# Tidying of the semaphore declarations, the wait in the input-transpose helper and the formatting of the output projection in the fused Mamba2, MLP and FFN kernel

A Trainium2 kernel in raw Bass, reviewed for correctness before it was run.

## The reference

~~~python
import numpy as np
import jax
import jax.numpy as jnp
def _softmax(x, axis=-1):
    return jax.nn.softmax(x, axis=axis)
def _gelu(x):
    return jax.nn.gelu(x, approximate=True)
def _silu(x):
    return jax.nn.silu(x)
def _sigmoid(x):
    return jax.nn.sigmoid(x)
def _layernorm(x, axis=-1, eps=1e-05):
    m = jnp.mean(x, axis=axis, keepdims=True)
    v = jnp.var(x, axis=axis, keepdims=True)
    return (x - m) / jnp.sqrt(v + eps)
def _scatter_add(tgt, idx, src, axis=0):
    return tgt.at[idx].add(src)
def _segment_sum(src, seg, n):
    return jax.ops.segment_sum(src, seg, n)
kernel_name = 'mk_seq_postln_d1_jaxref_r8_e4ae38'
def setup_inputs(seed: int=0):
    np.random.seed(seed)
    _w = jnp.asarray
    def _L0_attn_setup():
        import jax, jax.numpy as jnp
        import numpy as np
        D_MODEL = 512
        D_XB = 128
        D_INNER = 512
        HEADDIM = 128
        DSTATE = 128
        NHEADS = D_INNER // HEADDIM
        DCONV = 4
        INTER = 1792
        EPS = 1e-05
        CHUNK = 128
        def rmsnorm(x, w):
            return x * jax.lax.rsqrt(jnp.mean(x * x, axis=-1, keepdims=True) + EPS) * w
        def silu(x):
            return x * jax.nn.sigmoid(x)
        def mamba2(x, w_in, conv_w, conv_b, A_log, D, dt_bias, w_out):
            B, L, _ = x.shape
            H, P, N = (NHEADS, HEADDIM, DSTATE)
            G = D_XB // P
            rep = H // G
            zxbcdt = x @ w_in.T
            z, xs, Bs, Cs, dt = jnp.split(zxbcdt, [D_INNER, D_INNER + D_XB, D_INNER + 2 * D_XB, 2 * D_INNER + 2 * D_XB], axis=-1)
            xBC = jnp.concatenate([xs, Bs, Cs], axis=-1)
            conv = jax.lax.conv_general_dilated(xBC.transpose(0, 2, 1), conv_w[:, None, :], (1,), [(DCONV - 1, 0)], feature_group_count=conv_w.shape[0])
            xBC = silu(conv.transpose(0, 2, 1) + conv_b)
            xs, Bs, Cs = jnp.split(xBC, [D_XB, 2 * D_XB], axis=-1)
            dt = jax.nn.softplus(dt + dt_bias)
            A = -jnp.exp(A_log)
            xh = jnp.repeat(xs.reshape(B, L, G, P), rep, axis=2)
            Bh = jnp.repeat(Bs.reshape(B, L, G, N), rep, axis=2)
            Ch = Cs.reshape(B, L, H, N)
            c, Q = (L // CHUNK, CHUNK)
            a = (dt * A).reshape(B, c, Q, H).transpose(0, 1, 3, 2)
            dtc = dt.reshape(B, c, Q, H).transpose(0, 1, 3, 2)
            Xc = xh.reshape(B, c, Q, H, P).transpose(0, 1, 3, 2, 4)
            Bc = Bh.reshape(B, c, Q, H, N).transpose(0, 1, 3, 2, 4)
            Cc = Ch.reshape(B, c, Q, H, N).transpose(0, 1, 3, 2, 4)
            cs = jnp.cumsum(a, axis=-1)
            tri = jnp.tril(jnp.ones((Q, Q), bool))
            Ldec = jnp.where(tri, jnp.exp(cs[..., :, None] - cs[..., None, :]), 0.0)
            Xdt = Xc * dtc[..., None]
            att = jnp.einsum('bchqn,bchkn->bchqk', Cc, Bc) * Ldec
            Yd = jnp.einsum('bchqk,bchkp->bchqp', att, Xdt)
            dec_end = jnp.exp(cs[..., -1:] - cs)
            states = jnp.einsum('bchq,bchqn,bchqp->bchpn', dec_end, Bc, Xdt)
            g = jnp.exp(cs[..., -1])
            def step(S, inp):
                gk, st = inp
                return (gk[:, :, None, None] * S + st, S)
            S0 = jnp.zeros((B, H, P, N), x.dtype)
            _, prev = jax.lax.scan(step, S0, (g.transpose(1, 0, 2), states.transpose(1, 0, 2, 3, 4)))
            prev = prev.transpose(1, 0, 2, 3, 4)
            Yo = jnp.einsum('bchqn,bchpn,bchq->bchqp', Cc, prev, jnp.exp(cs))
            Y = (Yd + Yo).transpose(0, 1, 3, 2, 4).reshape(B, L, H, P)
            Y = Y + D[:, None] * xh
            y = Y.reshape(B, L, D_INNER) * silu(z)
            return y @ w_out.T
        key = jax.random.key(seed)
        ks = jax.random.split(key, 10)
        B, L = (2, 256)
        proj_out = 2 * D_INNER + 2 * D_XB + NHEADS
        conv_dim = 2 * D_XB + D_INNER
        return {'hidden_states': jax.random.normal(ks[0], (B, L, D_MODEL), jnp.float32), 'w_in': jax.random.normal(ks[1], (proj_out, D_MODEL), jnp.float32) * 0.02, 'conv_w': jax.random.normal(ks[2], (conv_dim, DCONV), jnp.float32) * 0.1, 'conv_b': jnp.zeros((conv_dim,), jnp.float32), 'A_log': jnp.log(jnp.arange(1, NHEADS + 1, dtype=jnp.float32)), 'D': jnp.ones((NHEADS,), jnp.float32), 'dt_bias': jax.random.normal(ks[3], (NHEADS,), jnp.float32) * 0.1, 'w_out': jax.random.normal(ks[4], (D_MODEL, D_INNER), jnp.float32) * 0.02, 'ln1_w': jnp.ones((D_MODEL,), jnp.float32), 'ln2_w': jnp.ones((D_MODEL,), jnp.float32), 'gate_w': jax.random.normal(ks[5], (INTER, D_MODEL), jnp.float32) * 0.02, 'up_w': jax.random.normal(ks[6], (INTER, D_MODEL), jnp.float32) * 0.02, 'down_w': jax.random.normal(ks[7], (D_MODEL, INTER), jnp.float32) * 0.02}
    _L0_attn_in = _L0_attn_setup()
    def _L0_ffn_setup():
        import jax, jax.numpy as jnp
        import numpy as np
        D = 512
        F = 1376
        B, S = (4, 256)
        key = jax.random.key(seed)
        k_x, k_g, k_u, k_d = jax.random.split(key, 4)
        scale = 0.02
        return {'x': jax.random.normal(k_x, (B, S, D), dtype=jnp.float32), 'W_gate': jax.random.normal(k_g, (F, D), dtype=jnp.float32) * scale, 'W_up': jax.random.normal(k_u, (F, D), dtype=jnp.float32) * scale, 'W_down': jax.random.normal(k_d, (D, F), dtype=jnp.float32) * scale}
    _L0_ffn_in = _L0_ffn_setup()
    _d = {'L0_attn_hidden_states': _L0_attn_in['hidden_states'], 'L0_attn_w_in': _L0_attn_in['w_in'], 'L0_attn_conv_w': _L0_attn_in['conv_w'], 'L0_attn_conv_b': _L0_attn_in['conv_b'], 'L0_attn_A_log': _L0_attn_in['A_log'], 'L0_attn_D': _L0_attn_in['D'], 'L0_attn_dt_bias': _L0_attn_in['dt_bias'], 'L0_attn_w_out': _L0_attn_in['w_out'], 'L0_attn_ln1_w': _L0_attn_in['ln1_w'], 'L0_attn_ln2_w': _L0_attn_in['ln2_w'], 'L0_attn_gate_w': _L0_attn_in['gate_w'], 'L0_attn_up_w': _L0_attn_in['up_w'], 'L0_attn_down_w': _L0_attn_in['down_w'], 'L0_ffn_W_gate': _L0_ffn_in['W_gate'], 'L0_ffn_W_up': _L0_ffn_in['W_up'], 'L0_ffn_W_down': _L0_ffn_in['W_down']}
    _x0 = _d['L0_attn_hidden_states']
    _d['L0_attn_hidden_states'] = jax.random.normal(jax.random.fold_in(jax.random.key(seed), 1), (1, 1024, 512), dtype=_x0.dtype)
    del _x0
    return _d
def reference(L0_attn_hidden_states, L0_attn_w_in, L0_attn_conv_w, L0_attn_conv_b, L0_attn_A_log, L0_attn_D, L0_attn_dt_bias, L0_attn_w_out, L0_attn_ln1_w, L0_attn_ln2_w, L0_attn_gate_w, L0_attn_up_w, L0_attn_down_w, L0_ffn_W_gate, L0_ffn_W_up, L0_ffn_W_down):
    def _L0_attn_ref(hidden_states, w_in, conv_w, conv_b, A_log, D, dt_bias, w_out, ln1_w, ln2_w, gate_w, up_w, down_w):
        import jax, jax.numpy as jnp
        import numpy as np
        D_MODEL = 512
        D_XB = 128
        D_INNER = 512
        HEADDIM = 128
        DSTATE = 128
        NHEADS = D_INNER // HEADDIM
        DCONV = 4
        INTER = 1792
        EPS = 1e-05
        CHUNK = 128
        def rmsnorm(x, w):
            return x * jax.lax.rsqrt(jnp.mean(x * x, axis=-1, keepdims=True) + EPS) * w
        def silu(x):
            return x * jax.nn.sigmoid(x)
        def mamba2(x, w_in, conv_w, conv_b, A_log, D, dt_bias, w_out):
            B, L, _ = x.shape
            H, P, N = (NHEADS, HEADDIM, DSTATE)
            G = D_XB // P
            rep = H // G
            zxbcdt = x @ w_in.T
            z, xs, Bs, Cs, dt = jnp.split(zxbcdt, [D_INNER, D_INNER + D_XB, D_INNER + 2 * D_XB, 2 * D_INNER + 2 * D_XB], axis=-1)
            xBC = jnp.concatenate([xs, Bs, Cs], axis=-1)
            conv = jax.lax.conv_general_dilated(xBC.transpose(0, 2, 1), conv_w[:, None, :], (1,), [(DCONV - 1, 0)], feature_group_count=conv_w.shape[0])
            xBC = silu(conv.transpose(0, 2, 1) + conv_b)
            xs, Bs, Cs = jnp.split(xBC, [D_XB, 2 * D_XB], axis=-1)
            dt = jax.nn.softplus(dt + dt_bias)
            A = -jnp.exp(A_log)
            xh = jnp.repeat(xs.reshape(B, L, G, P), rep, axis=2)
            Bh = jnp.repeat(Bs.reshape(B, L, G, N), rep, axis=2)
            Ch = Cs.reshape(B, L, H, N)
            c, Q = (L // CHUNK, CHUNK)
            a = (dt * A).reshape(B, c, Q, H).transpose(0, 1, 3, 2)
            dtc = dt.reshape(B, c, Q, H).transpose(0, 1, 3, 2)
            Xc = xh.reshape(B, c, Q, H, P).transpose(0, 1, 3, 2, 4)
            Bc = Bh.reshape(B, c, Q, H, N).transpose(0, 1, 3, 2, 4)
            Cc = Ch.reshape(B, c, Q, H, N).transpose(0, 1, 3, 2, 4)
            cs = jnp.cumsum(a, axis=-1)
            tri = jnp.tril(jnp.ones((Q, Q), bool))
            Ldec = jnp.where(tri, jnp.exp(cs[..., :, None] - cs[..., None, :]), 0.0)
            Xdt = Xc * dtc[..., None]
            att = jnp.einsum('bchqn,bchkn->bchqk', Cc, Bc) * Ldec
            Yd = jnp.einsum('bchqk,bchkp->bchqp', att, Xdt)
            dec_end = jnp.exp(cs[..., -1:] - cs)
            states = jnp.einsum('bchq,bchqn,bchqp->bchpn', dec_end, Bc, Xdt)
            g = jnp.exp(cs[..., -1])
            def step(S, inp):
                gk, st = inp
                return (gk[:, :, None, None] * S + st, S)
            S0 = jnp.zeros((B, H, P, N), x.dtype)
            _, prev = jax.lax.scan(step, S0, (g.transpose(1, 0, 2), states.transpose(1, 0, 2, 3, 4)))
            prev = prev.transpose(1, 0, 2, 3, 4)
            Yo = jnp.einsum('bchqn,bchpn,bchq->bchqp', Cc, prev, jnp.exp(cs))
            Y = (Yd + Yo).transpose(0, 1, 3, 2, 4).reshape(B, L, H, P)
            Y = Y + D[:, None] * xh
            y = Y.reshape(B, L, D_INNER) * silu(z)
            return y @ w_out.T
        res = hidden_states
        h = rmsnorm(hidden_states, ln1_w)
        h = res + mamba2(h, w_in, conv_w, conv_b, A_log, D, dt_bias, w_out)
        res = h
        h2 = rmsnorm(h, ln2_w)
        mlp = silu(h2 @ gate_w.T) * (h2 @ up_w.T) @ down_w.T
        return res + mlp
    def _L0_ffn_ref(x, W_gate, W_up, W_down):
        import jax, jax.numpy as jnp
        import numpy as np
        D = 512
        F = 1376
        B, S = (4, 256)
        out_shape = x.shape[:-1] + (W_down.shape[0],)
        xt = x.reshape(-1, x.shape[-1])
        up = xt @ W_up.T
        gate = jax.nn.silu(xt @ W_gate.T)
        y = gate * up @ W_down.T
        return y.reshape(out_shape)
    x = L0_attn_hidden_states
    x = _layernorm(x + _L0_attn_ref(x, L0_attn_w_in, L0_attn_conv_w, L0_attn_conv_b, L0_attn_A_log, L0_attn_D, L0_attn_dt_bias, L0_attn_w_out, L0_attn_ln1_w, L0_attn_ln2_w, L0_attn_gate_w, L0_attn_up_w, L0_attn_down_w), axis=-1)
    x = _layernorm(x + _L0_ffn_ref(x, L0_ffn_W_gate, L0_ffn_W_up, L0_ffn_W_down), axis=-1)
    return x
_drawn_inputs = setup_inputs
def setup_inputs(seed=0):
    import zlib
    import numpy as np
    out = dict(_drawn_inputs(seed))
    spreads = {'L0_attn_conv_b': (0.0, 0.8),
     'L0_attn_D': (1.0, 0.6),
     'L0_attn_ln1_w': (1.0, 0.6),
     'L0_attn_ln2_w': (1.0, 0.6)}
    factors = {'L0_attn_w_in': 8.0,
     'L0_attn_conv_w': 8.0,
     'L0_attn_A_log': 8.0,
     'L0_attn_dt_bias': 8.0,
     'L0_attn_w_out': 7.34,
     'L0_attn_gate_w': 64.0,
     'L0_attn_up_w': 64.0,
     'L0_attn_down_w': 64.0}
    for name, (base, spread) in spreads.items():
        noise = np.random.default_rng([zlib.crc32(name.encode()), seed]).standard_normal(out[name].shape)
        drawn = base * np.exp(spread * noise) if base else spread * noise
        out[name] = jnp.asarray(drawn.astype(out[name].dtype))
    for name, factor in factors.items():
        out[name] = (out[name] * factor).astype(out[name].dtype)
    return out
~~~

## The kernel before

This version passed the check below.

Parts that the change does not touch are left out, as marked.

~~~python
from contextlib import ExitStack
import numpy as np
import concourse.bass as bass
from concourse import mybir
F32 = mybir.dt.float32
F32R = mybir.dt.float32r
ALU = mybir.AluOpType
ACT = mybir.ActivationFunctionType
P = 128
L = 1024
DM = 512
KT = DM // P
H = 4
NCH = L // P
NHALF = 2
CPH = NCH // NHALF
HT = L // NHALF
TAPS = 4
HALO = TAPS - 1
CONV = 6
EPS = 1e-5
NEVER = -1e30
F_MLP, F_FFN = 1792, 1376
T_MLP = F_MLP // P
T_FFN = -(-F_FFN // P)
IN_TILES = [("dt", 0), ("conv", 1), ("conv", 0), ("conv", 2), ("conv", 3), ("conv", 4),
            ("conv", 5), ("z", 0), ("z", 1), ("z", 2), ("z", 3), ("pad", 0)]
IN_PAIRS = len(IN_TILES) // 2
STAGES = [(IN_PAIRS, H, T_MLP, 0), (IN_PAIRS, H, T_MLP, 1),
          (IN_PAIRS + T_MLP, H + T_MLP, T_FFN, 0), (IN_PAIRS + T_MLP, H + T_MLP, T_FFN, 1)]
BASE = [0, T_MLP, 2 * T_MLP, 2 * T_MLP + T_FFN]
STEPS = 2 * (T_MLP + T_FFN)
U0 = NHALF * IN_PAIRS
CONSTS = 5
SOFT_STEPS = 24
BETWEEN = {(-1, 4): 0, (0, 0): 1, (0, 1): 2, (1, 0): 3, (1, 1): 4, (1, 2): 5,
           (2, 0): 6, (2, 1): 7, (2, 2): 8, (2, 3): 9, (2, 4): 10}
BETWEEN_BANK = [0, 0, 0, 0, 1, 0, 0, 1, 0, 1, 0]
CONV_ORDER = [j for kind, j in IN_TILES if kind == "conv"]
IN_COUNT = len(IN_TILES) - 1
WARM_UP = 18
ATANH = [1.0 / (2 * n + 1) for n in range(8)]
def build(nc, x, pairs, downs, conv_w, conv_b, a_log, d_skip, dt_bias, ln1, ln2, out):
    ctx = ExitStack()
    with ctx:
        def sb(name, shape, dt=F32):
            return ctx.enter_context(nc.sbuf_tensor(name, shape, dt))
        def sem(name):
            return ctx.enter_context(nc.semaphore(name))
# ... lines 50 to 54 left out
        xbc = sb("xbc", [P, NHALF, CONV, HT])
        wo_hi = sb("wo_hi", [P, H, DM], F32R)
        wo_lo = sb("wo_lo", [P, H, DM], F32R)
        pair_raw = sb("pair_raw", [P, 2, 2, KT, P])
        pair_hi = sb("pair_hi", [P, 2, 2, KT, P], F32R)
# ... lines 60 to 74 left out
        dtb_b = sb("dtb_b", [P, H])
        neg_a = sb("neg_a", [P, H])
        cw = sb("cw", [P, CONV, TAPS])
        cb = sb("cb", [P, CONV])
        half_neg = sb("half_neg", [P, 1])
        minus_one = sb("minus_one", [P, 1])
        dt_row = sb("dt_row", [P, HT])
        dv = sb("dv", [P, 6, CPH, H])
        dt_c = sb("dt_c", [P, NHALF, CPH, H])
        a_c = sb("a_c", [P, CPH, H])
        a_hl = sb("a_hl", [P, NHALF, CPH, 2, H], F32R)
        bx = sb("bx", [P, 2, 2, P])
        r_hl = sb("r_hl", [P, 2, H, P], F32R)
        decay = sb("decay", [P, H, P])
        carry = sb("carry", [P, H, P])
        carry_last = sb("carry_last", [P, 2, H])
        ce = sb("ce", [P, H, P])
        att = sb("att", [P, 2, H, P])
        to_end = sb("to_end", [P, 2, H])
        xs = sb("xs", [P, 2, H, P])
        state = sb("state", [P, H, P])
        y = sb("y", [P, H, P])
        y_hl = sb("y_hl", [P, 2, 2, H, P], F32R)
        hid = sb("hid", [P, DM])
        normed = sb("normed", [P, 2, DM])
        junk = sb("junk", [P, DM], mybir.dt.bfloat16)
        ssq = sb("ssq", [P, 2, NCH])
        rms = sb("rms", [P, 2, NCH])
        bn = sb("bn", [P, CPH, 6])
        mv = sb("mv", [P, CPH, 2])
        rstd = sb("rstd", [P, CPH])
        shift = sb("shift", [P, CPH])
        gate_s = decay[:, :, :].rearrange("p h q -> p (h q)")
        gated = att[:, 0, :, :].rearrange("p h q -> p (h q)")
        g_hl = [r_hl[:, :, :, :].rearrange("p s h q -> p s (h q)"),
                y_hl[:, 0, :, :, :].rearrange("p s h q -> p s (h q)")]
        bank = [ctx.enter_context(nc.psum_tensor(f"bank{i}", [P, DM], F32)) for i in range(8)]
        B_IN = bank[0:2]
        B_S, B_D, B_E, B_Y, B_ST, B_O = bank[2:8]
        FIRST = [bank[0], B_D]
        B_ACC = bank[2:6]
        B_BX = bank[1]
        B_NT = [bank[6], bank[7]]
        def in_bank(half, i):
            return B_IN[BETWEEN_BANK[i] if half else i % 2]
        def x_bank(c):
            return [B_E, B_O, B_Y, B_ST][c] if c < CPH else [B_E, B_O][c % 2]
        def heads(b):
            return b[:, :].rearrange("p (h q) -> p h q", h=H)
        consts_in, ln1_in, ln2_in = sem("consts_in"), sem("ln1_in"), sem("ln2_in")
        x_in = [sem(f"x_in{c}") for c in range(NCH)]
        pair_in = [sem(f"pair_in{i}") for i in range(2)]
        down_in = [sem(f"down_in{i}") for i in range(2)]
        zeroed, masks, ones_rdy, diag_rdy, nega_rdy, aexp_rdy = map(
            sem, ("zeroed", "masks", "ones_rdy", "diag_rdy", "nega_rdy", "aexp_rdy"))
        phi, plo, pair_used, dhi, dlo, down_used = map(
            sem, ("pair_hi_rdy", "pair_lo_rdy", "pair_used", "down_hi_rdy", "down_lo_rdy", "down_used"))
        xsq, hsq, ms_rdy, rms_rdy, xn_rdy, xt_ps, xt_hi, xt_lo = map(
            sem, ("xsq", "hsq", "ms_rdy", "rms_rdy", "xn_rdy", "xt_ps", "xt_hi", "xt_lo"))
        first_hi, first_lo = sem("first_tile_hi"), sem("first_tile_lo")
        in_ps, in_free = sem("in_ps"), sem("in_free")
        cin_rdy, halo_rdy, tap_dve, conv_rdy, car_pre = map(
            sem, ("cin_rdy", "halo_rdy", "tap_dve", "conv_rdy", "car_pre"))
        dtt_ps, dt_sum, soft, dt_exp = map(sem, ("dtt_ps", "dt_sum", "soft", "dt_exp"))
        bxt_ps, bx_rdy = sem("bxt_ps"), sem("bx_rdy")
        r_rdy, s_ps, d_ps, e_ps, dec_exp, car_exp, end_rdy = map(
            sem, ("r_rdy", "s_ps", "d_ps", "e_ps", "dec_exp", "car_exp", "end_rdy"))
        att_mul, att_d, ce_rdy, xs_rdy = map(sem, ("att_mul", "att_d", "ce_rdy", "xs_rdy"))
        y_ps, st_ps, st_rdy, y_rdy, y_hi_s, y_lo_s = map(
            sem, ("y_ps", "st_ps", "state_rdy", "y_rdy", "y_hi_rdy", "y_lo_rdy"))
        o_ps, hid_rdy, hx_rdy, h2_rdy, h2t_ps, h2t_hi, h2t_lo = map(
            sem, ("o_ps", "hid_rdy", "hx_rdy", "h2_rdy", "h2t_ps", "h2t_hi", "h2t_lo"))
        up_ps, gate_ps, silu_rdy, g_rdy, g_hi_s, g_lo_s = map(
            sem, ("up_ps", "gate_ps", "silu_rdy", "g_rdy", "g_hi_rdy", "g_lo_rdy"))
        acc_ps, acc_free, bn_rdy, mv_rdy, ve_rdy, rstd_rdy, ln_rdy, lt_ps, lt_hi, lt_lo = map(
            sem, ("acc_ps", "acc_free", "bn_rdy", "mv_rdy", "ve_rdy", "rstd_rdy", "ln_rdy", "lt_ps", "lt_hi", "lt_lo"))
        minus_mean, shift_rdy, act_ln_rdy = sem("minus_mean"), sem("shift_rdy"), sem("act_ln_rdy")
        out_done = sem("out_done")
        def per_head(t):
            return t.rearrange("p (a h) -> p a h", a=1).to_broadcast([P, CPH, H])
        def wait(eng, s, value):
            if not isinstance(value, int) or value > 0:
                eng.wait_ge(s, value)
        block = ctx.enter_context(nc.Block())
        @block.sync
        def _(sp):
            def load_pair(u, tile, slot):
                wait(sp, plo, u - 1)
                sp.dma_start(pair_raw[:, slot, :, :, :], pairs[tile]).then_inc(pair_in[slot], 16)
            def load_down(v, tile, slot):
                wait(sp, dlo, v - 1)
                sp.dma_start(down_raw[:, slot, :], downs[tile]).then_inc(down_in[slot], 16)
            for c in range(CPH):
                sp.dma_start(resid[:, c, :], x[c]).then_inc(x_in[c], 16)
                if c == 0:
                    sp.dma_start(ln_b[:, :], ln1.to_broadcast([P, DM])).then_inc(ln1_in, 16)
            load_pair(0, 0, 0)
            load_pair(1, 1, 1)
            for dst, src in ((cw[:, :, :], conv_w), (cb[:, :], conv_b),
                             (dtb_b[:, :], dt_bias.to_broadcast([P, H])),
                             (neg_a[:, :], a_log.to_broadcast([P, H])),
                             (dskip_b[:, :], d_skip.to_broadcast([P, H]))):
                sp.dma_start(dst, src).then_inc(consts_in, 16)
            for c in range(CPH, NCH):
                sp.dma_start(resid[:, c, :], x[c]).then_inc(x_in[c], 16)
            load_down(0, 0, 0)
            load_down(1, 1, 1)
            for u in range(2, U0 + 2):
                load_pair(u, u % IN_PAIRS if u < U0 else IN_PAIRS + u - U0, u % 2)
                if u == 9:
                    sp.wait_ge(xn_rdy, NCH)
                    sp.dma_start(ln_b[:, :], ln2.to_broadcast([P, DM])).then_inc(ln2_in, 16)
                if u == 7:
                    load_down(2, 2, 0)
                    load_down(3, 3, 1)
            load_down(H, H, 0)
            for s, (p0, d0, n, half) in enumerate(STAGES):
                b = BASE[s]
                looped = (n - 2) // 2
                with sp.Fori(0, looped) as i:
                    for j in range(2):
                        load_pair(i * 2 + (U0 + b + j + 2), i * 2 + (p0 + j + 2), (b + j) % 2)
                        load_down(i * 2 + (H + b + j + 1), i * 2 + (d0 + j + 1), (b + j + 1) % 2)
                for k in range(2 * looped, n):
                    g = b + k
                    following = STAGES[s + 1] if s + 1 < len(STAGES) else None
                    if k + 2 < n:
                        load_pair(U0 + g + 2, p0 + k + 2, g % 2)
                    elif following:
                        load_pair(U0 + g + 2, following[0] + k + 2 - n, g % 2)
                    if k + 1 < n:
# ... lines 206 to 208 left out
            for half in range(NHALF):
                for t in range(CPH):
                    if half == 0:
                        sp.wait_ge(ln_rdy, NHALF * CPH + t + 1)
                    elif t < CPH - 1:
                        sp.wait_ge(act_ln_rdy, t + 1)
                    else:
                        sp.wait_ge(ln_rdy, (NHALF + 1) * CPH + 1)
                    sp.dma_start(out[half * CPH + t], resid[:, half * CPH + t, :]).then_inc(out_done, 16)
            sp.wait_ge(out_done, 16 * NCH)
        @block.gpsimd
        def _(pool):
# ... lines 221 to 245 left out
            for c in range(CPH):
                rms_of(0, c, xsq, c + 1)
            for j, (hi_signal, signal) in enumerate(((first_hi, first_lo), (phi, plo))):
                pool.wait_ge(hi_signal, 1)
                pool.tensor_tensor(pair_lo[:, 0, j, :, :], pair_raw[:, 0, j, :, :],
# ... lines 251 to 286 left out
            def out_weight_lo(v):
                pool.wait_ge(dhi, v + 1)
                pool.tensor_tensor(wo_lo[:, v, :], down_raw[:, v % 2, :], wo_hi[:, v, :].bitcast(F32), ALU.subtract)\
                    .then_inc(dlo, 1)
            def tri_times_a(n):
                half, c = divmod(n, CPH)
# ... lines 293 to 306 left out
                pool.wait_ge(car_exp, n + 1)
                wait(pool, y_ps, n)
                pool.tensor_tensor(ce[:, :, :], carry[:, :, :],
                                   xbc[:, half, 2:CONV, c * P:(c + 1) * P], ALU.mult).then_inc(ce_rdy, 1)
            softplus(0)
            tri_times_a(0)
            out_weight_lo(0)
            out_weight_lo(1)
            tri_times_a(1)
            decays(0)
            out_weight_lo(2)
            out_weight_lo(3)
            for it in range(NCH + 1):
                if it + 2 < NCH:
                    tri_times_a(it + 2)
                if it + 1 < NCH:
                    decays(it + 1)
                if it == 1:
                    softplus(1)
                if 1 <= it:
                    rms_of(1, NCH + it - 1, hsq, it)
                    pool.wait_ge(hid_rdy, it)
                    pool.tensor_tensor(resid[:, it - 1, :], resid[:, it - 1, :], hid[:, :], ALU.add)\
                        .then_inc(hx_rdy, 1)
            for s in range(len(STAGES)):
                for t in range(CPH):
                    n = s * CPH + t
                    pool.wait_ge(mv_rdy, n + 1)
                    pool.tensor_scalar(rstd[:, t:t + 1], mv[:, t, 1:2], EPS, None, ALU.add)\
                        .then_inc(ve_rdy, 1)
                    on_act = s == len(STAGES) - 1 and t < CPH - 1
                    if on_act:
                        pool.tensor_scalar(shift[:, t:t + 1], mv[:, t, 0:1], -1.0, None, ALU.mult)\
                            .then_inc(minus_mean, 1)
                    pool.wait_ge(ve_rdy, n + 1)
                    pool.tensor_tensor(rstd[:, t:t + 1], rstd[:, t:t + 1], half_neg[:, :], ALU.pow)\
                        .then_inc(rstd_rdy, 1)
                    if on_act:
                        pool.wait_ge(minus_mean, t + 1)
                        pool.wait_ge(rstd_rdy, n + 1)
                        pool.tensor_tensor(shift[:, t:t + 1], shift[:, t:t + 1], rstd[:, t:t + 1], ALU.mult)\
                            .then_inc(shift_rdy, 1)
        @block.tensor
        def _(pe):
            def three(dst, w_hi, w_lo, m_hi, m_lo, start, stop):
                pe.matmul(dst, w_hi, m_hi, start=start, stop=False)
                pe.matmul(dst, w_hi, m_lo, start=False, stop=False)
                return pe.matmul(dst, w_lo, m_hi, start=False, stop=stop)
            def transpose_chunk(dst, src, signal):
                for k in range(KT):
                    last = pe.transpose(dst[:, k * P:(k + 1) * P], src[:, k * P:(k + 1) * P], ident[:, :])
                last.then_inc(signal, 1)
            def x_t(c):
                pe.wait_ge(xn_rdy, c + 1)
                if c >= CPH:
                    wait(pe, xt_lo, c - 1 if c >= CPH + 2 else CPH)
                transpose_chunk(x_bank(c), normed[:, c % 2, :], xt_ps)
            def project(half, i):
                u, j = half * IN_PAIRS + i // 2, i % 2
                n = half * IN_COUNT + i
                if n == 0:
                    pe.wait_ge(first_lo, 1)
                    for part, b in enumerate(FIRST):
                        pe.wait_ge(xt_lo, CPH // 2 * (part + 1))
                        tok = slice(part * HT // 2, (part + 1) * HT // 2)
                        for k in range(KT):
                            last = three(b[:, 0:HT // 2], pair_hi[:, 0, 0, k, :], pair_lo[:, 0, 0, k, :],
                                         act_hi[:, 0, k, tok], act_lo[:, 0, k, tok], k == 0, k == KT - 1)
                    last.then_inc(in_ps, 1)
                    return
                pe.wait_ge(plo, u + 1)
                if half == 0:
                    wait(pe, in_free, n - 1)
                else:
                    former = [j for j in range(i) if BETWEEN_BANK[j] == BETWEEN_BANK[i]]
                    pe.wait_ge(in_free, IN_COUNT + (former[-1] + 1 if former else 0))
                for k in range(KT):
                    last = three(in_bank(half, i)[:, :], pair_hi[:, u % 2, j, k, :], pair_lo[:, u % 2, j, k, :],
                                 act_hi[:, half, k, :], act_lo[:, half, k, :], k == 0, k == KT - 1)
                last.then_inc(in_ps, 1)
            def dt_t(half):
                pe.wait_ge(in_free, half * IN_COUNT + 1)
                wait(pe, dec_exp, 2 * half)
                for c in range(CPH):
                    last = pe.transpose(B_D[:, c * P:(c + 1) * P], dt_row[:, c * P:(c + 1) * P], ident[:, :])
                last.then_inc(dtt_ps, 1)
            def bx_t(n):
                half, c = divmod(n, CPH)
                pe.wait_ge(conv_rdy, half * CONV + 2)
                if n == 0:
                    pe.wait_ge(in_free, IN_COUNT - 1)
                wait(pe, bx_rdy, n)
                for (it, _), i in BETWEEN.items():
                    if it == n - 2 and BETWEEN_BANK[i] == 1:
                        pe.wait_ge(in_free, IN_COUNT + i + 1)
                for i, tile in enumerate((1, 0)):
                    last = pe.transpose(B_BX[:, i * P:(i + 1) * P], xbc[:, half, tile, c * P:(c + 1) * P],
                                        ident[:, :])
                last.then_inc(bxt_ps, 1)
            def flat(t):
                return t.rearrange("p h q -> p (h q)")
            def scores(n):
                half, c = divmod(n, CPH)
                tok = slice(c * P, (c + 1) * P)
                wait(pe, dec_exp, n)
                if n == 0:
                    pe.wait_ge(dt_sum, 1)
                    pe.wait_ge(ones_rdy, 4)
                if n == 2:
                    pe.wait_ge(dt_sum, 3)
                pe.matmul(B_D[:, :], ident_r[:, :], flat(never[:, :, :]), start=True, stop=False)
                pe.wait_ge(r_rdy, n + 1)
                for i in range(2):
                    last = pe.matmul(B_D[:, :], strict[:, :], flat(r_hl[:, i, :, :]), start=False, stop=i == 1)
                last.then_inc(d_ps, 1)
                if n == 0:
                    pe.wait_ge(xt_lo, NCH)
                wait(pe, car_exp, n)
                for i in range(2):
                    last = pe.matmul(B_E[:, :], ones[:, :], flat(r_hl[:, i, :, :]), start=i == 0, stop=i == 1)
                last.then_inc(e_ps, 1)
                pe.wait_ge(conv_rdy, (half + 1) * CONV)
                wait(pe, att_mul, n)
                pe.matmul(B_S[:, :], xbc[:, half, 1, tok], xbc[:, half, 2:CONV, tok], start=True, stop=True)\
                    .then_inc(s_ps, 1)
            def mix(n):
                wait(pe, y_rdy, n)
                if n:
                    pe.wait_ge(ce_rdy, n + 1)
                    pe.wait_ge(st_rdy, n)
                    for h in range(H):
                        pe.matmul(B_Y[:, h * P:(h + 1) * P], state[:, h, :], ce[:, h, :],
                                  start=h == 0, stop=False, skip_group_check=True)
                pe.wait_ge(att_d, n + 1)
                pe.wait_ge(bx_rdy, n + 1)
                pe.matmul(B_Y[:, :], bx[:, n % 2, 1, :], flat(att[:, n % 2, :, :]), start=n == 0, stop=True,
                          skip_group_check=True).then_inc(y_ps, 1)
                if n < NCH - 1:
                    pe.wait_ge(xs_rdy, n + 1)
                    wait(pe, h2t_lo, n - 2)
                    pe.matmul(B_ST[:, :], bx[:, n % 2, 0, :], flat(xs[:, n % 2, :, :]), start=True, stop=True)\
                        .then_inc(st_ps, 1)
            def out_proj(n):
                if n == 0:
                    pe.wait_ge(dlo, H)
                pe.wait_ge(y_lo_s, n + 1)
                wait(pe, hid_rdy, n)
                for h in range(H):
                    last = three(B_O[:, :], y_hl[:, n % 2, 0, h, :], y_hl[:, n % 2, 1, h, :], wo_hi[:, h, :], wo_lo[:, h, :],
                                 h == 0, h == H - 1)
                last.then_inc(o_ps, 1)
            def h2_t(n):
                pe.wait_ge(h2_rdy, n + 1)
                pe.wait_ge(st_rdy, min(n + 3, NCH - 1))
                wait(pe, h2t_lo, n)
                transpose_chunk(B_ST, normed[:, n % 2, :], h2t_ps)
            def fill(it, place):
                if (it, place) in BETWEEN:
                    i = BETWEEN[it, place]
                    if BETWEEN_BANK[i] == 1:
                        pe.wait_ge(bx_rdy, it + 2)
                    project(1, i)
            pe.wait_ge(masks, 1)
            for _ in range(WARM_UP):
                pe.transpose(B_IN[1][:, 0:P], ident[:, :], ident[:, :])
            for c in range(CPH):
                x_t(c)
            for i in range(IN_COUNT):
                project(0, i)
                if i == 1:
                    dt_t(0)
                if i % 2 and i < 8:
                    x_t(CPH + i // 2)
            bx_t(0)
            scores(0)
            pe.wait_ge(xt_lo, NCH)
            fill(-1, 4)
            bx_t(1)
            for it in range(NCH):
                if it + 1 < NCH:
                    scores(it + 1)
                fill(it, 0)
                if it == 0:
                    dt_t(1)
                mix(it)
                fill(it, 1)
                if it >= 1:
                    out_proj(it - 1)
                fill(it, 2)
                if it >= 2:
                    h2_t(it - 2)
                fill(it, 3)
                fill(it, 4)
                if it + 2 < NCH:
                    bx_t(it + 2)
            def gate_up(i, c, half):
                pe.wait_ge(plo, i * 2 + (c + U0 + 1))
                for j, (freed, signal) in enumerate(((silu_rdy, gate_ps), (g_rdy, up_ps))):
                    if c == 0 and j == 0:
                        pe.wait_ge(in_free, NHALF * IN_COUNT)
                    elif c == 0:
                        pe.wait_ge(bx_rdy, NCH)
                    else:
                        pe.wait_ge(freed, i * 2 + c)
                    for k in range(KT):
                        last = three(B_IN[j][:, :], pair_hi[:, c % 2, j, k, :], pair_lo[:, c % 2, j, k, :],
                                     act_hi[:, half, k, :], act_lo[:, half, k, :], k == 0, k == KT - 1)
                    last.then_inc(signal, 1)
            def down(i, c, start, stop):
                pe.wait_ge(dlo, i * 2 + (c + H + 1))
                pe.wait_ge(g_lo_s, i * 2 + (c + 1))
                for t in range(CPH):
                    tok = slice(t * P, (t + 1) * P)
                    last = three(B_ACC[t][:, :], g_hl[c % 2][:, 0, tok], g_hl[c % 2][:, 1, tok],
                                 down_hi[:, c % 2, :], down_lo[:, c % 2, :], start, stop)
                    if stop and t < CPH - 1:
                        last.then_inc(acc_ps, 1)
                last.then_inc(down_used, 1)
            def ln_t(half, part):
                for t in (2 * part, 2 * part + 1):
                    n = half * CPH + t
                    pe.wait_ge(ln_rdy, n + 1)
                    wait(pe, lt_lo, n - 1)
                    transpose_chunk(B_NT[n % 2], resid[:, n, :], lt_ps)
            pe.wait_ge(h2t_lo, CPH)
            gate_up(0, 0, 0)
            h2_t(NCH - 2)
            out_proj(NCH - 1)
            for s, (p0, d0, n, half) in enumerate(STAGES):
                b = BASE[s]
                gate_up(0, b + 1, half)
                if s:
                    pe.wait_ge(acc_free, CPH * s)
                else:
                    h2_t(NCH - 1)
                    pe.wait_ge(y_rdy, NCH)
# ... lines 543 to 553 left out
                if s + 1 < len(STAGES):
                    if s:
                        pe.wait_ge(lt_lo, CPH * s)
                    else:
                        pe.wait_ge(h2t_lo, NCH)
                    gate_up(0, b + n, STAGES[s + 1][3])
                down(0, b + n - 1, False, True)
        @block.scalar
        def _(act):
            def split_pair(i, c):
                act.wait_ge(pair_in[c % 2], i * 16 + 16 * (c // 2 + 1))
                act.activation(pair_hi[:, c % 2, :, :, :].rearrange("p j k f -> p (j k f)"),
                               pair_raw[:, c % 2, :, :, :].rearrange("p j k f -> p (j k f)"), ACT.Copy)\
                    .then_inc(phi, 1)
            def split_down(i, c, dst):
                act.wait_ge(down_in[c % 2], i * 16 + 16 * (c // 2 + 1))
                act.activation(dst, down_raw[:, c % 2, :], ACT.Copy).then_inc(dhi, 1)
            def square(src, which, c, signal):
                wait(act, xsq, NCH * which)
# ... lines 573 to 583 left out
            def leave(half, i):
# ... lines 585 to 588 left out
                if kind == "dt":
                    if half == 0:
                        for part, first in enumerate(FIRST):
                            last = act.activation(dt_row[:, part * HT // 2:(part + 1) * HT // 2],
                                                  first[:, 0:HT // 2], ACT.Copy)
                        last.then_inc(in_free, 1)
                    else:
                        act.wait_ge(dtt_ps, 1)
                        act.activation(dt_row[:, :], b[:, :], ACT.Copy).then_inc(in_free, 1)
                elif kind == "conv":
# ... lines 599 to 604 left out
                    act.activation(xbc[:, half, j, :], b[:, :], ACT.Identity,
                                   scale=cw[:, j, HALO:TAPS], bias=cb[:, j:j + 1]).then_inc(in_free, 1)
                else:
                    act.activation(zs[:, half, j, :], b[:, :], ACT.Silu).then_inc(in_free, 1)
                if i % 2 or i == IN_COUNT - 1:
# ... lines 610 to 630 left out
            def scale_x(n):
# ... lines 632 to 634 left out
                for h in range(H):
                    last = act.activation(xs[:, n % 2, h, :], bx[:, n % 2, 1, :], ACT.Copy,
                                          scale=to_end[:, n % 2, h:h + 1])
                last.then_inc(xs_rdy, 1)
            def y_hi(n):
                act.wait_ge(y_rdy, n + 1)
                wait(act, o_ps, n - 1)
                act.activation(y_hl[:, n % 2, 0, :, :], y[:, :, :], ACT.Copy).then_inc(y_hi_s, 1)
            def leave_between(it, place):
                if (it, place) in BETWEEN:
# ... lines 645 to 653 left out
            for c in range(CPH):
                transposed_hi(xt_ps, c + 1, x_bank(c), c, xt_hi)
                if c == 0:
                    act.wait_ge(pair_in[0], 16)
                    act.activation(pair_hi[:, 0, 0, :, :], pair_raw[:, 0, 0, :, :], ACT.Copy).then_inc(first_hi, 1)
            act.activation(pair_hi[:, 0, 1, :, :], pair_raw[:, 0, 1, :, :], ACT.Copy).then_inc(phi, 1)
            split_pair(0, 1)
            act.wait_ge(consts_in, CONSTS * 16)
# ... lines 662 to 665 left out
            for i in range(IN_COUNT):
# ... lines 667 to 672 left out
                if i == 8:
                    split_down(0, 0, wo_hi[:, 0, :])
                    split_down(0, 1, wo_hi[:, 1, :])
                if i % 2 and i // 2 < CPH:
                    transposed_hi(xt_ps, CPH + i // 2 + 1, x_bank(CPH + i // 2), CPH + i // 2, xt_hi)
            exps(0)
            bx_copy(0)
            split_down(0, 2, wo_hi[:, 2, :])
            split_down(0, 3, wo_hi[:, 3, :])
            leave_between(-1, 4)
            scale_x(0)
# ... lines 684 to 711 left out
            def gated_step(i, c):
# ... lines 713 to 721 left out
                if c < STEPS - 1:
                    if c:
                        act.wait_ge(down_used, i * 2 + c)
                    split_down(i, c + H + 1, down_hi[:, (c + 1) % 2, :])
            def ln_hi(half, part):
                for t in (2 * part, 2 * part + 1):
                    n = half * CPH + t
                    transposed_hi(lt_ps, n + 1, B_NT[n % 2], n, lt_hi)
            for s, (p0, d0, n, half) in enumerate(STAGES):
                b = BASE[s]
# ... lines 732 to 754 left out
        def _(dve):
            def f32(t):
                return t.bitcast(F32)
            def pair_rest(i, c):
                dve.wait_ge(phi, i * 2 + (c + 1))
                dve.tensor_tensor(pair_lo[:, c % 2, :, :, :].rearrange("p j k f -> p (j k f)"),
                                  pair_raw[:, c % 2, :, :, :].rearrange("p j k f -> p (j k f)"),
                                  f32(pair_hi[:, c % 2, :, :, :].rearrange("p j k f -> p (j k f)")),
                                  ALU.subtract).then_inc(plo, 1)
            def down_rest(i, c, hi, lo):
                dve.wait_ge(dhi, i * 2 + (c + 1))
                dve.tensor_tensor(lo, down_raw[:, c % 2, :], f32(hi), ALU.subtract).then_inc(dlo, 1)
            def x_norm(c):
                dve.wait_ge(rms_rdy, c + 1)
# ... lines 769 to 799 left out
            def attention(n):
# ... lines 801 to 806 left out
                for h in range(H):
                    last = dve.scalar_tensor_tensor(out=att[:, n % 2, h, :], in0=B_S[:, h * P:(h + 1) * P],
                                                    scalar=dt_c[:, half, c, h:h + 1], in1=decay[:, h, :],
                                                    op0=ALU.mult, op1=ALU.mult)
                last.then_inc(att_mul, 1)
                dve.wait_ge(att_mul, n + 1)
                if n == 0:
# ... lines 814 to 823 left out
            def y_rest(n):
                dve.wait_ge(y_hi_s, n + 1)
                dve.tensor_tensor(y_hl[:, n % 2, 1, :, :], y[:, :, :], f32(y_hl[:, n % 2, 0, :, :]), ALU.subtract)\
                    .then_inc(y_lo_s, 1)
            def update_state(n):
# ... lines 829 to 831 left out
                for h in range(H):
                    last = dve.scalar_tensor_tensor(out=state[:, h, :], in0=state[:, h, :],
                                                    scalar=carry_last[:, n % 2, h:h + 1],
                                                    in1=B_ST[:, h * P:(h + 1) * P], op0=ALU.mult, op1=ALU.add)
                last.then_inc(st_rdy, 1)
            def hidden(n):
                dve.wait_ge(o_ps, n + 1)
                wait(dve, hx_rdy, n)
                wait(dve, hsq, n)
                wait(dve, h2_rdy, n)
                dve.tensor_tensor(hid[:, :], B_O[:, :], resid[:, n, :], ALU.add).then_inc(hid_rdy, 1)
            def h2_norm(n):
                dve.wait_ge(rms_rdy, NCH + n + 1)
# ... lines 845 to 858 left out
            for c in range(CPH):
                transposed_lo(xt_hi, c + 1, x_bank(c), c, xt_lo)
            dve.wait_ge(plo, 1)
            pair_rest(0, 1)
            x_norm(CPH)
# ... lines 864 to 873 left out
            for p in range(IN_PAIRS):
# ... lines 875 to 884 left out
                if p < CPH:
                    transposed_lo(xt_hi, CPH + p + 1, x_bank(CPH + p), CPH + p, xt_lo)
                if p < 2:
                    x_norm(CPH + p + 2)
# ... lines 889 to 935 left out
            def join(s, t):
                n = STAGES[s][3] * CPH + t
                if t < CPH - 1:
                    dve.wait_ge(acc_ps, s * (CPH - 1) + t + 1)
                else:
                    dve.wait_ge(down_used, BASE[s] + STAGES[s][2])
                dve.wait_ge(hx_rdy, NCH)
                dve.tensor_tensor(resid[:, n, :], B_ACC[t][:, :], resid[:, n, :], ALU.add).then_inc(acc_free, 1)
            def moments(s, t):
                count = s * CPH + t + 1
                dve.wait_ge(acc_free, count)
                dve.bn_stats(bn[:, t, :], resid[:, STAGES[s][3] * CPH + t, :]).then_inc(bn_rdy, 1)
                dve.wait_ge(bn_rdy, count)
                dve.bn_aggr(mv[:, t, :], bn[:, t, :]).then_inc(mv_rdy, 1)
            def ln_apply(s, t):
                n = STAGES[s][3] * CPH + t
                dve.wait_ge(rstd_rdy, s * CPH + t + 1)
                dve.tensor_scalar(resid[:, n, :], resid[:, n, :], mv[:, t, 0:1], rstd[:, t:t + 1],
                                  ALU.subtract, ALU.mult).then_inc(ln_rdy, 1)
            def ln_lo(half, part):
                for t in (2 * part, 2 * part + 1):
                    n = half * CPH + t
                    transposed_lo(lt_hi, n + 1, B_NT[n % 2], n, lt_lo)
            h2_norm(NCH - 2)
            for s, (p0, d0, n, half) in enumerate(STAGES):
                b = BASE[s]
                gated_step(0, b)
                if s:
                    for t in range(CPH):
                        join(s - 1, t)
                    for t in range(CPH):
                        moments(s - 1, t)
                else:
                    h2_lo(NCH - 2)
                    hidden(NCH - 1)
                    h2_norm(NCH - 1)
                gated_step(0, b + 1)
                if s:
                    for t in range(CPH):
                        ln_apply(s - 1, t)
                else:
                    h2_lo(NCH - 1)
                for part, (first, end) in enumerate(loops(s)):
# ... lines 979 to 991 left out
def loops(s):
    pairs = (STAGES[s][2] - 2) // 2 - (s == len(STAGES) - 1)
    cuts = [0, pairs // 3, 2 * (pairs // 3), pairs] if s in (1, 2) else [0, pairs]
    return list(zip(cuts, cuts[1:]))
def _feature_tiles(w, tiles):
# ... lines 997 to 1003 left out
def kernel(**inputs):
# ... lines 1005 to 1009 left out
    blank = np.zeros_like(w_in[0])
    firsts = [blank if kind == "pad" else w_in[row[kind] + j] for kind, j in IN_TILES]
    projections = np.stack(firsts).reshape(IN_PAIRS, 2, P, KT, P)
    mlp = np.stack([_feature_tiles(a[f"attn_{n}_w"], T_MLP) for n in ("gate", "up")], axis=1)
# ... lines 1014 to 1029 left out
    args = [nc.dram_tensor(k, v.shape, F32, kind="ExternalInput").ap() for k, v in arrays.items()]
    out = nc.dram_tensor("out", (NCH, P, DM), F32, kind="ExternalOutput").ap()
# ... lines 1032 to 1035 left out
~~~

## The change

The edit cleans up the kernel without changing its schedule. It drops a semaphore that no engine uses and splits a long declaration so that the three final-transpose semaphores stand on their own line. It writes the bank-reuse threshold in `x_t` as a `max` instead of a conditional, and wraps a long call in `out_proj`.

~~~diff
--- before.py
+++ after.py
@@ -126,10 +126,10 @@
         pair_in = [sem(f"pair_in{i}") for i in range(2)]
         down_in = [sem(f"down_in{i}") for i in range(2)]
         zeroed, masks, ones_rdy, diag_rdy, nega_rdy, aexp_rdy = map(
             sem, ("zeroed", "masks", "ones_rdy", "diag_rdy", "nega_rdy", "aexp_rdy"))
-        phi, plo, pair_used, dhi, dlo, down_used = map(
-            sem, ("pair_hi_rdy", "pair_lo_rdy", "pair_used", "down_hi_rdy", "down_lo_rdy", "down_used"))
+        phi, plo, dhi, dlo, down_used = map(
+            sem, ("pair_hi_rdy", "pair_lo_rdy", "down_hi_rdy", "down_lo_rdy", "down_used"))
         xsq, hsq, ms_rdy, rms_rdy, xn_rdy, xt_ps, xt_hi, xt_lo = map(
             sem, ("xsq", "hsq", "ms_rdy", "rms_rdy", "xn_rdy", "xt_ps", "xt_hi", "xt_lo"))
         first_hi, first_lo = sem("first_tile_hi"), sem("first_tile_lo")
         in_ps, in_free = sem("in_ps"), sem("in_free")
@@ -145,10 +145,11 @@
         o_ps, hid_rdy, hx_rdy, h2_rdy, h2t_ps, h2t_hi, h2t_lo = map(
             sem, ("o_ps", "hid_rdy", "hx_rdy", "h2_rdy", "h2t_ps", "h2t_hi", "h2t_lo"))
         up_ps, gate_ps, silu_rdy, g_rdy, g_hi_s, g_lo_s = map(
             sem, ("up_ps", "gate_ps", "silu_rdy", "g_rdy", "g_hi_rdy", "g_lo_rdy"))
-        acc_ps, acc_free, bn_rdy, mv_rdy, ve_rdy, rstd_rdy, ln_rdy, lt_ps, lt_hi, lt_lo = map(
-            sem, ("acc_ps", "acc_free", "bn_rdy", "mv_rdy", "ve_rdy", "rstd_rdy", "ln_rdy", "lt_ps", "lt_hi", "lt_lo"))
+        acc_ps, acc_free, bn_rdy, mv_rdy, ve_rdy, rstd_rdy, ln_rdy = map(
+            sem, ("acc_ps", "acc_free", "bn_rdy", "mv_rdy", "ve_rdy", "rstd_rdy", "ln_rdy"))
+        lt_ps, lt_hi, lt_lo = map(sem, ("lt_ps", "lt_hi", "lt_lo"))
         minus_mean, shift_rdy, act_ln_rdy = sem("minus_mean"), sem("shift_rdy"), sem("act_ln_rdy")
         out_done = sem("out_done")
         def per_head(t):
             return t.rearrange("p (a h) -> p a h", a=1).to_broadcast([P, CPH, H])
@@ -358,9 +359,9 @@
                 last.then_inc(signal, 1)
             def x_t(c):
                 pe.wait_ge(xn_rdy, c + 1)
                 if c >= CPH:
-                    wait(pe, xt_lo, c - 1 if c >= CPH + 2 else CPH)
+                    pe.wait_ge(xt_lo, max(CPH, c - 1))
                 transpose_chunk(x_bank(c), normed[:, c % 2, :], xt_ps)
             def project(half, i):
                 u, j = half * IN_PAIRS + i // 2, i % 2
                 n = half * IN_COUNT + i
@@ -451,10 +452,10 @@
                     pe.wait_ge(dlo, H)
                 pe.wait_ge(y_lo_s, n + 1)
                 wait(pe, hid_rdy, n)
                 for h in range(H):
-                    last = three(B_O[:, :], y_hl[:, n % 2, 0, h, :], y_hl[:, n % 2, 1, h, :], wo_hi[:, h, :], wo_lo[:, h, :],
-                                 h == 0, h == H - 1)
+                    last = three(B_O[:, :], y_hl[:, n % 2, 0, h, :], y_hl[:, n % 2, 1, h, :],
+                                 wo_hi[:, h, :], wo_lo[:, h, :], h == 0, h == H - 1)
                 last.then_inc(o_ps, 1)
             def h2_t(n):
                 pe.wait_ge(h2_rdy, n + 1)
                 pe.wait_ge(st_rdy, min(n + 3, NCH - 1))
~~~

## The check

The check is the build for the chip, then a run in the instruction-level simulator with its race detector on. The run must end, and the outputs must be finite and agree with the reference within bounds. The ways it can end:

A. it passes
B. a data race: two accesses to the same memory (SBUF, PSUM or DRAM) that nothing orders, a PSUM bank conflict among them
C. a semaphore race: a wait that different increments can meet, or an increment or clear that is not ordered with a wait and can change what the wait sees
D. deadlock or hang: instructions wait on each other for ever, whether the build finds the cycle, the simulator stops, or the run times out
E. NaN or inf turns up in an output or on the way
F. wrong values: finite, but they differ from the reference by more than the check allows
G. a read of memory that was never written or still holds another tile's data, or an access out of bounds
H. the build refuses the kernel: no space, an operand or instruction that the hardware rules do not allow, or a check of the builder such as low-precision accumulation
I. the chip stops the program with an error

## The review, before the run

The edit touches four places. Each is checked for what it emits, since the version before it passed.

**Removal of `pair_used`.** This is the riskiest item, because parts of the file are not shown. A remaining use would be a Python `NameError` at build.
- The functions `load_pair`, `split_pair` and `pair_rest`, which handle the pair buffers, are visible in full. `load_pair` waits `plo` at `u - 1`. `split_pair` waits `pair_in` and increments `phi`. `pair_rest` waits `phi` and increments `plo`.
- On the tensor engine, `project` ends in `last.then_inc(in_ps, 1)` and `gate_up` in `last.then_inc(signal, 1)`, where the signal is `gate_ps` or `up_ps`.
- No visible instruction increments `pair_used`, and all tensor-engine readers of `pair_hi` and `pair_lo` are in those two functions.
- A wait on it in a left-out line, unless another left-out line increments it, would have had no increment to meet it, and the earlier version would have hung.
- Reuse of `pair_hi` must already rest on `in_ps`, `gate_ps` and `up_ps`, which do not change.

**Unpacking of the declarations.** A mismatch in count or order would fail the build or swap two signals.
- First map: five targets `phi, plo, dhi, dlo, down_used` against five names, in matching order.
- Second map: seven targets from `acc_ps` to `ln_rdy` against seven names, in matching order.
- Third map: `lt_ps, lt_hi, lt_lo` against three names, in matching order.
- All names stay distinct. Later semaphores may get an index one lower, but the code refers to them only by object.
- The total falls from 94 to 93. The Trainium skill's first page (Trainium Kernel Development and Optimization) gives 256 per core, of which some are reserved; the version before passed with 94, so space is no concern.

**`x_t` threshold.** The old value was `c - 1 if c >= CPH + 2 else CPH`; the new one is `max(CPH, c - 1)`, with `CPH = 4`.
- c=4: old 4, new max(4, 3) = 4.
- c=5: old 4, new max(4, 4) = 4.
- c=6: old 5, new 5.
- c=7: old 6, new 6.

The branch still applies only under `if c >= CPH`. The helper `wait` skips only values of zero or below, so calling `pe.wait_ge` directly emits the same instruction.

**Bank safety at those values.** `x_bank` gives `B_E` for c=4 and c=6, and `B_O` for c=5 and c=7.
- c=4 and c=5 overwrite the banks of chunks 0 and 1, which `xt_lo >= 4` releases.
- c=6 overwrites chunk 4's bank and needs `xt_lo >= 5`. c=7 overwrites chunk 5's bank and needs 6. Both hold exactly.
- `normed[:, c % 2, :]` is still guarded by `xn_rdy` at `c + 1`.

**Progress.** DVE runs `transposed_lo` for chunks 0 to 3 before the `IN_PAIRS` loop, so `xt_lo` reaches 4 without needing chunk 4. Within that loop, chunk `CPH + p` raises it to 5 + p. The c=6 wait needs only p=0 and the c=7 wait only p=1. No cycle is added.

**`out_proj`.** Only the line break moves. The arguments of `three` are still destination, `y_hl` high, `y_hl` low, `wo_hi`, `wo_lo`, `h == 0`, `h == H - 1`. The start and stop flags, and so the accumulation group in `B_O`, are the same. `y_lo_s`, `hid_rdy` and `dlo` still guard it.

**Final transposes.** `ln_t` still waits `lt_lo` and signals `lt_ps`. `ln_hi` and `ln_lo` still pass `lt_ps`, `lt_hi` and `lt_lo`.

**Untouched.** No buffer, shape, dtype, DMA, loop bound or arithmetic changes, so uninitialised reads and numerics stand as in the version that passed.

The place that deserves the least trust is the deleted `pair_used`, since a stray mention in an omitted line cannot be ruled out by sight. The visible producers and consumers make one very unlikely.

Chances: A 96%, B 0.5%, C 0.3%, D 0.5%, E 0.1%, F 0.3%, G 0.2%, H 2%, I 0.1%.

Forecast: A.

## The result

The version passed the check.

## Which parts matter

Each of these was run through the same check:

- the change without its part at lines 130 to 131 (from `phi, plo, pair_used, dhi, dlo, down_used = map(`) of the kernel before: passed the check
- the change without its part at lines 149 to 150 (from `acc_ps, acc_free, bn_rdy, mv_rdy, ve_rdy, rstd_rdy, ln_rdy, lt_ps, lt_`) of the kernel before: passed the check
- the change without its part at lines 362 to 362 (from `wait(pe, xt_lo, c - 1 if c >= CPH + 2 else CPH)`) of the kernel before: passed the check

## Why

The version passed, and the code shows why: the edit leaves the same instructions, waits and increments in place, one unused semaphore aside.

**The dropped semaphore.** `pair_used` appears in the printed code only in its declaration. The printed waits around the buffers it might have guarded name other signals; what holds back an overwrite of `pair_hi` until the tensor engine has read it is not in the printed lines.
- `load_pair` refills `pair_raw` after `wait(sp, plo, u - 1)`.
- `pair_rest` waits `phi` before it subtracts.
- `project` waits `first_lo` before the matmuls of its first tile and `plo` before the others; `gate_up` waits `plo`.

The full version building and running shows that no executed line still needs the name. The run with the old declaration kept also passed, so the semaphore made no difference to the check either way. A slip that removed only the target, leaving six names for five targets, would have raised a Python unpacking error at build (not run).

**The split declaration.** Ten targets became seven plus three, and the name strings split the same way. The engines use the Python objects, so what matters is that each variable gets its own semaphore. By the printed declarations the total goes from 94 to 93. The run with the old single declaration kept passed as well.

**The threshold in `x_t`.** This is the only touched line that emits a wait, so a slip here could have changed ordering. `x_t` runs its wait for c = 4 to 7, and `pe.wait_ge(xt_lo, max(CPH, c - 1))` gives 4, 4, 5, 6. The old conditional gave 4, 4, 5, 6. The old helper skipped only values of zero or below, so calling `pe.wait_ge` directly changes nothing.

These values are enough for the banks, with one `xt_lo` increment per chunk, as `pe.wait_ge(xt_lo, NCH)` after all eight chunks suggests.
- Chunks 4 and 5 reuse the banks of chunks 0 and 1, and a count of 4 covers both.
- Chunk 6 reuses `B_E` from chunk 4, whose release is count 5.
- Chunk 7 reuses `B_O` from chunk 5, whose release is count 6.

Three slips, none of them run, mark the edges.
- `max(CPH, c - 2)` would let chunk 6 go at 4 and chunk 7 at 5. The `xt_lo` wait would then no longer cover the low part of the chunk before it in that bank. That need not be a race here: `x_t` also waits `xn_rdy`, and the vector engine's printed order puts `transposed_lo` of chunks 4 and 5 before `x_norm` of chunks 6 and 7.
- `min` in place of `max` would give 3 for chunk 4 and 4 for chunks 6 and 7, below the counts that release the banks of chunks 6 and 7, so that their order too would rest on `xn_rdy`.
- `c + 1` would hang. In tensor-engine order the wait for 5 in `x_t(4)` stands before the chunk's transpose. The fifth increment comes from `transposed_lo` of that same chunk on the vector engine, which needs that transpose.

The run with the old conditional kept passed too, as equal values predict.

**The wrapped call.** The arguments of `three` keep their order, and `h == 0` and `h == H - 1` stay the start and stop flags. No run leaves this part out alone; the full version's pass covers it.

The three leave-out runs show that none of those parts is needed to repair another. They do not compare emitted instruction streams, so identity of the streams rests on reading.

## On a chip

No chip run is shown. The Trainium skill's PSUM page says that overlapping accesses by two engines to one bank and quadrant raise an error and can return wrong data. By the code the `x_t` waits that separate such accesses keep their old values, so the edit gives no new reason for a chip to differ, but the pass does not prove the whole kernel on hardware.

## The review in hindsight

The forecast of A was right. The deciding step was tabulating the one live line: "c=6: old 5, new 5" and "c=7: old 6, new 6", followed by matching those values against `x_bank`. That closed both the race and the hang for the only touched line that emits a wait. The review also checked that `xt_lo` can reach each value in the order in which the vector engine runs.

One statement was too strong. "A mismatch in count or order would fail the build or swap two signals" holds for count only. A different order of names against targets would only attach the wrong label to a semaphore. Each variable would still hold its own object, and every engine uses that same variable, so no signal would be swapped. This did not affect the result.

The doubt about `pair_used` in lines left out was reasonable, and the reasoning from the visible waits and increments pointed the right way. The run settled it.

## What to carry to other kernels

When a wait threshold is rewritten in another form, tabulate old and new values over every trip that reaches it, then check each against the last reader of the buffer being reused. When a semaphore is deleted, list the signals that actually order its buffers. When a declaration list is split, check that targets and names agree in number and that each variable still gets a distinct semaphore; the order of the labels does not order anything.
